# A change to a kernel

A Trainium2 kernel in raw Bass. Each change is traced through the code before it is run; then its result is given, and at the end why.

## The inputs

From the reference program:

~~~python
kernel_name = 'mk_adj_preln_d4_adj_r2_f6c5da'
~~~

The reference program's inputs, by name, type and shape:

~~~text
x: float32 [8, 1024, 128]
adj: int32 [8, 1024, 1024]
L0_gnn_W: float32 [256, 128]
L0_gnn_b: float32 [128]
L1_gnn_W: float32 [128, 128]
L1_gnn_a: float32 [256, 1]
L2_gnn_W: float32 [128, 128]
L2_gnn_a: float32 [1, 256]
L3_gnn_w_rel1: float32 [2, 128, 128]
L3_gnn_w_root1: float32 [128, 128]
L3_gnn_b1: float32 [128]
L3_gnn_w_rel2: float32 [2, 128, 128]
L3_gnn_w_root2: float32 [128, 128]
L3_gnn_b2: float32 [128]
~~~

## The kernel

This version passes the check below. Parts that the changes do not touch are left out, as marked.

~~~python
from contextlib import ExitStack
import concourse.bass as bass
from concourse import mybir
ALU = mybir.AluOpType
ACT = mybir.ActivationFunctionType
AX_X = mybir.AxisListType.X
F32 = mybir.dt.float32
F16 = mybir.dt.float16
BF16 = mybir.dt.bfloat16
I32 = mybir.dt.int32
U32 = mybir.dt.uint32
P = 128
EPS = 1e-5
SLOPE = 0.2
BIG = 9e15
SAMPLES = 25
SLOTS = (25, 25, 18, 14, 12, 11, 9, 8)
FIRST = (0, 25, 50, 68, 0, 12, 25, 34)
FREED = (-2, 0, None, None, 1, None, 2, None)
HALVED = {1: 20, 2: 16, 3: 13}
GROWS = 92
EIGHT = 8
LAST0 = tuple(max(s - EIGHT, 1) for s in SLOTS)
FIRST0 = (64, 0, 81, 17, 23, 27, 30, 31)
FREED0 = (1, 3, 3, 4, 5, 6, 7, 8)
KINDS = SAMPLES + 1
GROUPS = 256
SPREADS = (range(0, 5), range(5, 8))
HALF = 512
ROOT_SEED = 1597463007.0
def gnn_stack(nc, x, adj, L0_gnn_W, L0_gnn_b, L1_gnn_W, L1_gnn_a, L2_gnn_W, L2_gnn_a,
              L3_gnn_w_rel1, L3_gnn_w_root1, L3_gnn_b1, L3_gnn_w_rel2, L3_gnn_w_root2, L3_gnn_b2, out):
    B, N, C = x.shape
    T = N // P
    ROUNDS = -(-SAMPLES // 8)
    assert C == P and T == 8
    with ExitStack() as ctx:
        def sb(name, shape, dt):
            return ctx.enter_context(nc.sbuf_tensor(name, shape, dt))
        def sem(name):
            return ctx.enter_context(nc.semaphore(name))
        h0_rows = [nc.dram_tensor(f"h0_rows{q}", [N + 1, C], F32, kind="Internal").ap() for q in range(2)]
        agg_rows = nc.dram_tensor("agg_rows", [N, C], F32, kind="Internal").ap()
        ident = sb("ident", [P, P], F32)
        ident_bf = sb("ident_bf", [P, P], BF16)
        ones = sb("ones", [P, P], F32)
        ones_bf = sb("ones_bf", [P, P], BF16)
        before_bf = sb("before_bf", [P, P], BF16)
        zero_row = sb("zero_row", [1, C], F32)
        countdown = sb("countdown", [P, N], F16)
        w0 = sb("w0", [P, 2, C], F32)
        b0_row = sb("b0_row", [1, HALF], F32)
        w1 = sb("w1", [P, C], F32)
        w2 = sb("w2", [P, C], F32)
        w1T = sb("w1T", [P, C], F32)
        w2T = sb("w2T", [P, C], F32)
        att_cols = sb("att_cols", [P, 4], F32)
        score_w = sb("score_w", [P, 5, P], F32)
        conv_w = sb("conv_w", [P, 4, C], F32)
# ... lines 60 to 76 left out
        node_key = sb("node_key", [P, T], F16)
        order = [sb(f"order{q}", [P, T, KINDS], U32) for q in range(2)]
        atleast = sb("atleast", [P, T, KINDS + 1], BF16)
        exactly = sb("exactly", [P, T, KINDS], BF16)
        places = sb("places", [P, T, KINDS], F32)
        placed = sb("placed", [P, T], F32)
        position = sb("position", [P, T], F32)
# ... lines 84 to 88 left out
        hn = sb("hn", [P, T, C], F32)
        hT = sb("hT", [P, N], F32)
        aggT = sb("aggT", [P, N], F32)
        lin0 = sb("lin0", [P, N], F32)
        gn = sb("gn", [P, T, C], F32)
        rowneg02 = sb("rowneg02", [P, N], F32)
        colneg = sb("colneg", [P, T], F32)
        degree = sb("degree", [P, T], F32)
        rdegree = sb("rdegree", [P, T], F32)
        tmp = sb("tmp", [P, N], F32)
        att_wide = tmp[:, 0:4 * P].rearrange("p (a c) -> p a c", a=4)
        score = sb("score", [P, 2, N], F32)
        prob = sb("prob", [P, 2, N], F32)
        probT = sb("probT", [P, 2, N], F32)
        negmax = sb("negmax", [P, T], F32)
        total = sb("total", [P, T], F32)
        rtotal = sb("rtotal", [P, T], F32)
        gz = sb("gz", [P, 2, C], F32)
        wide = score[:, :, :].rearrange("p a n -> p (a n)").rearrange("p (t j) -> p t j", t=T)
        eight_order = order[1][:, :, 0:EIGHT]
        eight_best = lin0[:, :].rearrange("p (t c) -> p t c", t=T)
        onehot0 = mask[:, :, :].bitcast(F16)
        parts = score[:, :, :].bitcast(BF16).rearrange("p a n -> p (a n)")[:, 0:3 * N].rearrange("p (a n) -> p a n", a=3)
        ideg = probT[:, 0, :]
        pos = probT[:, 1, :]
        rest = prob[:, 0, :]
        ebuf = prob[:, 1, :]
        hcT = sb("hcT", [P, N], F32)
        stats = sb("stats", [P, 2, T, 6], F32)
        mv = sb("mv", [P, 2, T, 2], F32)
        var = sb("var", [P, 2, T], F32)
        root = sb("root", [P, 2, T], F32)
        shift = sb("shift", [P, 2, T], F32)
        conv_negb = sb("conv_negb", [P, 2], F32)
        half = sb("half", [P, 2, T], F32)
        sq = sb("sq", [P, 2, T], F32)
        psA, psB, psC, psD = [ctx.enter_context(nc.psum_tensor(n, [P, N], F32)) for n in ("psA", "psB", "psC", "psD")]
        sorted_keys = psC[:, HALF:HALF + T * KINDS].rearrange("p (t c) -> p t c", t=T)
        counts = psC[:, 0:T * KINDS].rearrange("p (t c) -> p t c", t=T)
        consts_ready = sem("consts_ready")
        weights_in = sem("weights_in")
        wT_ps = sem("wT_ps")
        wT_sb = sem("wT_sb")
        att_wide_ready = sem("att_wide_ready")
        score_w_ps = sem("score_w_ps")
        score_w_sb = sem("score_w_sb")
        zero_stored = sem("zero_stored")
        sp_turn = sem("sp_turn")
        dve_turn = sem("dve_turn")
        act_turn = sem("act_turn")
        pe_turn = sem("pe_turn")
        pool_turn = sem("pool_turn")
        x_in = sem("x_in")
        adj_in = [sem(f"adj_in{i}") for i in range(2)]
        raw_used = sem("raw_used")
        kinds_sb = sem("kinds_sb")
        x0_in = sem("x0_in")
        norm0_ready = sem("norm0_ready")
        norm_ready = sem("norm_ready")
        h0_ready = sem("h0_ready")
        h0_stored = sem("h0_stored")
        kraw_in = [sem(f"kraw_in{i}") for i in range(3)]
        counted = sem("counted")
        rank_ps = sem("rank_ps")
        onehot_ready = sem("onehot_ready")
        lists_ps = sem("lists_ps")
        lists_ready = sem("lists_ready")
        gathered = [sem(f"gathered{t}") for t in range(T)]
        spare_in = sem("spare_in")
        spare_used = sem("spare_used")
        rest_done = sem("rest_done")
        reduced = sem("reduced")
        agg_scattered = sem("agg_scattered")
        agg_in = sem("agg_in")
        h0T_ps = sem("h0T_ps")
# ... lines 164 to 198 left out
        ideg_ps = sem("ideg_ps")
        ideg_sb = sem("ideg_sb")
        neigh_ps = sem("neigh_ps")
        neighT_sb = sem("neighT_sb")
# ... lines 203 to 211 left out
        def rows_of(g, t):
            return 16 * (EIGHT + LAST0[t] - SLOTS[t]) + 16 * SLOTS[t] * (g + 1)
        COLS = [slice(h * HALF, (h + 1) * HALF) for h in range(N // HALF)]
        TILES = [range(h * T // 2, (h + 1) * T // 2) for h in range(2)]
        block = ctx.enter_context(nc.Block())
        @block.sync
        def _(sp):
            def load_x0(g, q):
                sp.dma_start(h0[q][:, :, :], x_v[g]).then_inc(x0_in, 16)
            def load_x(g, q):
                sp.dma_start(xs[q][:, :, :], x_v[g]).then_inc(x_in, 16)
            def store_h0(g, q):
                sp.wait_ge(h0_ready, g + 1)
                sp.sem_inc(sp_turn, 1)
                sp.dma_start(h0_rows[q][0:N].rearrange("(t p) c -> p t c", p=P), h0[q][:, :, :]).then_inc(h0_stored, 16)
            def load_adj(g, t, first=False):
                if not first:
                    sp.wait_ge(raw_used, 8 * g + t - 1)
                    sp.sem_inc(sp_turn, 1)
                sp.dma_start(raw[:, t % 2, :], adj_v[g, t]).then_inc(adj_in[t % 2], 16)
            def load_kinds(g, t, first=False):
                if not first:
                    sp.wait_ge(kinds_sb, 8 * g + (t - 2 if t >= 3 else (-1, 0, -2)[t]))
                    sp.sem_inc(sp_turn, 1)
                sp.dma_start(kraw[:, t % 3, :], adj_v[g, t]).then_inc(kraw_in[t % 3], 16)
            def load_agg(g, first=False):
                if not first:
                    sp.wait_ge(hnT_ps, 6 * g)
                    sp.sem_inc(sp_turn, 1)
                    sp.wait_ge(rest_ready, 8 * g - 6)
                    sp.sem_inc(sp_turn, 1)
                sp.wait_ge(agg_scattered, 16 * T * (g + 1))
                sp.sem_inc(sp_turn, 1)
                sp.dma_start(hn[:, :, :], agg_rows.rearrange("(t p) c -> p t c", p=P)).then_inc(agg_in, 16)
# ... lines 246 to 265 left out
            ):
                sp.dma_start(dst, src).then_inc(weights_in, 16)
            for r in range(HALF // C):
                sp.dma_start(b0_row[0:1, r * C:(r + 1) * C], L0_gnn_b.rearrange("(a o) -> a o", a=1)).then_inc(weights_in, 16)
            load_x0(1, 1)
# ... lines 271 to 321 left out
        def _(pool):
# ... lines 323 to 335 left out
            nc.gpsimd.memset(atleast[:, :, 0:1], 1.0)
            nc.gpsimd.memset(atleast[:, :, KINDS:KINDS + 1], 0.0)
            nc.gpsimd.iota(node_key[:, :], pattern=[[-P, T]], base=N, channel_multiplier=-1, allow_small_or_imprecise_dtypes=True)
            nc.gpsimd.affine_select(out=before_bf[:, :], in_=ones_bf[:, :], compare_op=ALU.is_gt, fill=0.0, base=0,
# ... lines 340 to 343 left out
            def gather_eight():
                pool.wait_ge(h0_stored, 16)
                pool.sem_inc(pool_turn, 1)
                for h in range(2):
                    pool.wait_ge(eight_ready, h + 1)
                    for t in TILES[h]:
                        for s in range(EIGHT):
                            row = EIGHT * t + s
                            nc.gpsimd.indirect_dma_start(
                                out=gath[:, row * C:(row + 1) * C], out_offset=None, in_=h0_rows[0][:, :],
                                in_offset=bass.IndirectOffsetOnAxis(ap=eight_order[:, t, s:s + 1], axis=0)).then_inc(gathered[t], 16)
            def gather_slot(q, t, s, dst, parts=P):
                return nc.gpsimd.indirect_dma_start(
                    out=dst[0:parts], out_offset=None, in_=h0_rows[q][:, :],
                    in_offset=bass.IndirectOffsetOnAxis(ap=order[q][0:parts, t, s:s + 1], axis=0))
            def scatter_best(g, q, t):
                pool.wait_ge(reduced, 8 * g + t + 1)
                pool.sem_inc(pool_turn, 1)
                nc.gpsimd.indirect_dma_start(
                    out=agg_rows[:, :], out_offset=bass.IndirectOffsetOnAxis(ap=order[q][:, t, SAMPLES:KINDS], axis=0),
                    in_=best[:, t, :], in_offset=None,
                ).then_inc(agg_scattered, 16)
            def gather_tile(g, q, t, first):
                slots = SLOTS[t]
                if first:
                    pool.wait_ge(eight_reduced, FREED0[t])
                elif FREED[t] is not None:
                    pool.wait_ge(reduced, 8 * g + FREED[t])
                pool.sem_inc(pool_turn, 1)
                if first:
                    for s in range(LAST0[t]):
                        row = FIRST0[t] + s
                        gather_slot(q, t, EIGHT + s, gath[:, row * C:(row + 1) * C]).then_inc(gathered[t], 16)
                    if EIGHT + LAST0[t] < SAMPLES:
                        beyond = pool.value_load(order[q][0:1, t, EIGHT + LAST0[t]:EIGHT + LAST0[t] + 1], min_val=0, max_val=N)
                        gather_rest(q, t, g, FIRST0[t], EIGHT + LAST0[t], beyond)
                    if t >= 1:
                        pool.sem_inc(rest_done, 1)
                    return
                for s in range(slots):
                    row = FIRST[t] + s
                    gather_slot(q, t, s, gath[:, row * C:(row + 1) * C],
                                P // 2 if s >= HALVED.get(t, SAMPLES) else P).then_inc(gathered[t], 16)
                if t in HALVED:
                    beyond = pool.value_load(order[q][P // 2:P // 2 + 1, t, HALVED[t]:HALVED[t] + 1], min_val=0, max_val=N)
                    gather_rest(q, t, g, FIRST[t], HALVED[t], beyond)
                if slots < SAMPLES:
                    beyond = pool.value_load(order[q][0:1, t, slots:slots + 1], min_val=0, max_val=N)
                    gather_rest(q, t, g, FIRST[t], slots, beyond)
                if t >= 1:
                    pool.sem_inc(rest_done, 1)
            def gather_rest(q, t, g, row, begin, beyond):
                with pool.If(beyond < N):
                    head = gath[:, row * C:(row + 1) * C]
                    pool.wait_ge(gathered[t], rows_of(g, t))
                    pool.sem_inc(pool_turn, 1)
                    steps = {"n": 0}
                    def link(ins):
                        steps["n"] += 1
                        ins.then_inc(spare_used, 1)
                        pool.wait_ge(spare_used, steps["n"])
                        pool.sem_inc(pool_turn, 1)
                    for s in range(begin, SAMPLES):
                        gather_slot(q, t, s, spare[:, :]).then_inc(spare_in, 16)
                        pool.reg_add(spare_count, spare_count, 16)
                        pool.wait_ge(spare_in, spare_count)
                        pool.sem_inc(pool_turn, 1)
                        link(nc.gpsimd.tensor_tensor(larger[:, :], head, spare[:, :], ALU.subtract))
                        link(nc.gpsimd.tensor_scalar(larger[:, :], larger[:, :], 0.0, None, ALU.is_gt))
                        link(nc.gpsimd.tensor_tensor(head, head, larger[:, :], ALU.mult))
                        link(nc.gpsimd.tensor_scalar(larger[:, :], larger[:, :], -1.0, 1.0, ALU.mult, ALU.add))
                        link(nc.gpsimd.tensor_tensor(spare[:, :], spare[:, :], larger[:, :], ALU.mult))
                        link(nc.gpsimd.tensor_tensor(head, head, spare[:, :], ALU.add))
                    pool.sem_clear(spare_used)
            def gather(g, q, first=False):
                if not first:
                    pool.wait_ge(h0_stored, 16 * g + 16)
                    pool.sem_inc(pool_turn, 1)
                pool.wait_ge(lists_ready, g + 1)
                for t in range(T):
                    gather_tile(g, q, t, first)
                    if 3 <= t < T - 1:
                        scatter_best(g, q, t - 3)
                for t in range(4, T):
                    scatter_best(g, q, t)
            gather_eight()
            gather(0, 0, first=True)
            with pool.Fori(0, (B - 2) // 2) as pair:
                gather(pair * 2 + 1, 1)
                gather(pair * 2 + 2, 0)
            gather(B - 1, 1)
        @block.scalar
        def _(act):
            def projections(g, layer, more=False):
                for h in range(2):
                    act.wait_ge(hnT_ps, 6 * g + 2 * layer + h + 1)
                    nc.scalar.activation(hT[:, COLS[h]], psB[:, COLS[h]], ACT.Relu).then_inc(hT_sb, 1)
                if more:
                    act.wait_ge(half0_ps, g + 2)
                    nc.scalar.copy(lin0[:, :], psA[:, :]).then_inc(half0_sb, 1)
                act.wait_ge(rows_ps, 2 * g + 1 + layer)
                if layer == 1:
                    nc.scalar.mul(rowneg02[:, :], psC[:, :], SLOPE)
                act.wait_ge(columns_ps, 2 * g + 1 + layer)
                nc.scalar.mul(colneg[:, :], psD[:, 0:T], (1.0 - SLOPE, SLOPE - 1.0)[layer]).then_inc(scores_sb, 1)
                if layer == 0:
                    act.wait_ge(scores_sb, 2 * g + 1)
                    act.sem_inc(act_turn, 1)
                    bend(g, 0)
                act.wait_ge(proj_ps, 2 * g + 1 + layer)
                nc.scalar.copy(gn[:, :, :].rearrange("p t c -> p (t c)"), (psB, psA)[layer][:, :]).then_inc(proj_sb, 1)
            def softmax(g, layer, t):
                n = 8 * layer + t
                act.wait_ge(score_ready, 16 * g + n + 1)
                if layer == 0 and t >= 2:
                    act.wait_ge(pv_done, 8 * g + t - 1)
                if layer == 1 and t >= 2:
                    act.wait_ge(probT_ps, 8 * g + t - 1)
                nc.scalar.activation(prob[:, t % 2, :], score[:, t % 2, :], ACT.Exp, bias=negmax[:, t:t + 1],
                                     scale=-1.0, accum_out=total[:, t:t + 1]).then_inc(prob_sb, 1)
            def scale_rows(g, t):
                if t == 0:
                    act.wait_ge(proj_sb, 2 * g + 1)
                if t >= 2:
                    act.wait_ge(pv_done, 8 * g + t - 1)
                act.wait_ge(rtotal_ready, 8 * g + t + 1)
                nc.scalar.activation(gz[:, t % 2, :], gn[:, t, :], ACT.Copy, scale=rtotal[:, t:t + 1]).then_inc(gz_ready, 1)
            def bend(g, t):
                if t >= 2:
                    act.wait_ge(score_ready, 16 * g + t - 1)
                nc.scalar.activation((tmp, hcT)[t % 2][:, :], psC[:, :], ACT.Relu, bias=colneg[:, t:t + 1]).then_inc(bend_sb, 1)
            def move_probT(g, t):
                act.wait_ge(probT_ps, 8 * g + t + 1)
                if t >= 2:
                    act.wait_ge(ctx_done, 8 * g + t - 1)
                nc.scalar.copy(probT[:, t % 2, :], (psB, psD)[t % 2][:, :]).then_inc(probT_sb, 1)
            def copy_kinds(g, t):
                act.wait_ge(kraw_in[t % 3], 16 * ((3, 3, 2)[t % 3] * g + t // 3 + 1))
                nc.scalar.copy(kinds[:, t, :], kraw[:, t % 3, :]).then_inc(kinds_sb, 1)
            def normalise0(g, q):
                for t in range(T):
                    last = nc.scalar.activation(h0[q][:, t, :], h0[q][:, t, :], ACT.Relu, bias=shift[:, 1, t:t + 1],
                                                scale=root[:, 1, t:t + 1])
                last.then_inc(h0_ready, 1)
            def normalise_x(g, q, layer):
                act.wait_ge(norm_ready, 3 * g + layer)
                for h in range(2):
                    for t in TILES[h]:
                        last = nc.scalar.activation(hn[:, t, :], xs[q][:, t, :], ACT.Identity, bias=shift[:, 0, t:t + 1],
                                                    scale=root[:, 0, t:t + 1])
                    last.then_inc(hn_ready, 1)
            def elu(g, n):
                src = psC if n == 0 else psD
                for h in range(2):
                    if n == 0:
                        act.wait_ge(att1_ps, 2 * g + h + 1)
                    else:
                        act.wait_ge(conv_ps, 4 * g + 2 * (n - 1) + h + 1)
                    nc.scalar.activation(ebuf[:, COLS[h]], src[:, COLS[h]], ACT.Relu, scale=-1.0,
                                         bias=0.0 if n == 0 else conv_negb[:, n - 1:n]).then_inc(elu_arg, 1)
                    if n > 0:
                        nc.scalar.activation(pos[:, COLS[h]], src[:, COLS[h]], ACT.Relu, bias=conv_b[:, n - 1:n])
                    act.wait_ge(elu_arg, 6 * g + 2 * n + h + 1)
                    nc.scalar.activation(ebuf[:, COLS[h]], ebuf[:, COLS[h]], ACT.Exp, scale=-1.0).then_inc(elu_sb, 1)
            def split(g, n):
                for h in range(2):
                    if n == 0:
                        act.wait_ge(hn_ready, 6 * g + 4 + h + 1)
                        nc.scalar.activation(parts[:, 0, COLS[h]], hn[:, :, :].rearrange("p t c -> p (t c)")[:, COLS[h]],
                                             ACT.Relu).then_inc(part_sb, 1)
                    else:
                        act.wait_ge(hc_ps, 4 * g + h + 1)
                        nc.scalar.copy(parts[:, 0, COLS[h]], psB[:, COLS[h]]).then_inc(part_sb, 1)
                for k in range(1, 3):
                    for h in range(2):
                        act.wait_ge(rest_ready, 8 * g + 4 * n + 2 * (k - 1) + h + 1)
                        nc.scalar.copy(parts[:, k, COLS[h]], (rest, tmp)[k - 1][:, COLS[h]]).then_inc(part_sb, 1)
            def move_h0T(g):
                act.wait_ge(h0T_ps, g + 1)
                nc.scalar.copy(aggT[:, :], psB[:, :]).then_inc(h0T_sb, 1)
            def move_aggT(g):
                for h in range(2):
                    act.wait_ge(aggT_ps, 2 * g + h + 1)
                    nc.scalar.copy(aggT[:, COLS[h]], psC[:, COLS[h]]).then_inc(aggT_sb, 1)
            def iteration(g, q, left=4):
                if left >= 1:
# ... lines 530 to 538 left out
                for h in range(2):
                    nc.scalar.copy(hT[:, COLS[h]], psB[:, COLS[h]]).then_inc(hT_sb, 1)
                elu(g, 0)
                if left >= 1:
# ... lines 543 to 554 left out
                for h in range(2):
                    act.wait_ge(hnT_ps, 6 * g + 4 + h + 1)
                    nc.scalar.activation(hT[:, COLS[h]], psB[:, COLS[h]], ACT.Relu).then_inc(hT_sb, 1)
                split(g, 0)
                act.wait_ge(ideg_ps, g + 1)
                nc.scalar.copy(ideg, psC[:, :]).then_inc(ideg_sb, 1)
                elu(g, 1)
                split(g, 1)
                if left >= 1:
                    act.wait_ge(mask_ready, 3 * g + 3)
# ... lines 565 to 580 left out
            act.wait_ge(score_w_ps, 1)
            turned = psB[:, 0:HALF].rearrange("p (l a c) -> p l a c", l=2, a=2)
            score_w_v = score_w[:, 0:4, :].rearrange("p (l a) c -> p l a c", l=2)
            nc.scalar.mul(score_w[:, 0, :], turned[:, 0, 0, :], 1.0 - SLOPE)
# ... lines 585 to 600 left out
        def _(dve):
            chain = {"n": 0}
            def step(ins):
                chain["n"] += 1
                ins.then_inc(dve_step, 1)
                return chain["n"]
            def link(ins):
                dve.wait_ge(dve_step, step(ins))
            def settle_links():
                dve.wait_ge(dve_step, chain["n"])
            def restart_links():
                dve.sem_clear(dve_step)
                chain["n"] = 0
                finished.clear()
                last_pass.clear()
                spread_done.clear()
            V = nc.vector
            def flat(a):
                return a.rearrange("p t c -> p (t c)")
            def moments(*sources):
# ... lines 621 to 629 left out
                link(last)
                link(V.tensor_scalar(v, mv[:, w, :, 1], EPS, None, ALU.add))
                V.tensor_scalar(y.bitcast(I32), v.bitcast(I32), -0.5, ROOT_SEED, ALU.mult, ALU.add)
                link(V.tensor_scalar(hv, v, -0.5, None, ALU.mult))
                for _ in range(3):
                    link(V.tensor_tensor(sv, y, y, ALU.mult))
# ... lines 636 to 640 left out
            MAKE = 5
            PASSES = MAKE + 2 * ROUNDS - 1
# ... lines 643 to 676 left out
            def select(g, q, tiles, passes=range(PASSES), first=False):
                for n in passes:
                    for t in tiles:
                        select_pass(g, q, t, n, first)
# ... lines 681 to 701 left out
            def pick_pass(q, t, n):
                keys = found[:, t, 0:min(8 * (n // 2) + 8, SAMPLES), :].rearrange("p s b -> p (s b)")
                eight = slice(8 * (n // 2), 8 * (n // 2) + 8)
                dve.wait_ge(dve_step, spread_done[t])
                if n % 2 == 0:
                    spread_done[t] = step(V.max(top[q][:, t, eight], keys))
                else:
                    spread_done[t] = step(V.match_replace(keys, top[q][:, t, eight], keys, 0.0))
            PICKS = 2 * ROUNDS - 1
            def pick(q, which, passes=range(2 * ROUNDS - 1)):
                for n in passes:
                    for t in SPREADS[which]:
                        pick_pass(q, t, n)
            def list_eight(h):
                w = slice(TILES[h][0], TILES[h][-1] + 1)
                spread(0, TILES[h], EIGHT)
                for t in TILES[h]:
                    dve.wait_ge(dve_step, spread_done[t])
                    last = V.max(top[0][:, t, 0:EIGHT], found[:, t, 0:EIGHT, :].rearrange("p s b -> p (s b)"))
                link(last)
                V.tensor_scalar(eight_order[:, w, :], top[0][:, w, 0:EIGHT], -1.0, float(N), ALU.mult, ALU.add).then_inc(eight_ready, 1)
            def reduce_eight(t):
                dve.wait_ge(gathered[t], 16 * EIGHT)
                dve.sem_inc(dve_turn, 1)
                V.tensor_reduce(out=eight_best[:, t, :],
                                in_=gath[:, EIGHT * t * C:EIGHT * (t + 1) * C].rearrange("p (s c) -> p c s", c=C),
                                axis=AX_X, op=ALU.max).then_inc(eight_reduced, 1)
            def join_eight():
                dve.wait_ge(eight_reduced, T)
                dve.wait_ge(agg_in, 16)
                V.tensor_tensor(flat(hn[:, :, :]), flat(hn[:, :, :]), lin0[:, :], ALU.max).then_inc(eight_joined, 1)
            def classes(g, q):
                dve.wait_ge(dve_step, spread_done[T - 1])
                V.tensor_copy(top[q][:, :, SAMPLES], node_key[:, :])
                link(V.tensor_scalar(atleast[:, :, 1:KINDS], top[q][:, :, 0:SAMPLES], 0.0, None, ALU.is_gt))
                V.tensor_tensor(exactly[:, :, :], atleast[:, :, 0:KINDS], atleast[:, :, 1:KINDS + 1], ALU.subtract).then_inc(counted, 1)
            def place(g):
                dve.wait_ge(rank_ps, g + 1)
                link(V.tensor_tensor(places[:, :, :], counts, exactly[:, :, :], ALU.mult))
                link(V.tensor_reduce(out=placed[:, :], in_=places[:, :, :], axis=AX_X, op=ALU.add))
                return step(V.tensor_scalar(position[:, :], placed[:, :], -1.0, float(N), ALU.mult, ALU.add))
            def mark(placed_at, place_of=onehot):
                dve.wait_ge(dve_step, placed_at)
                for t in range(T):
                    last = V.tensor_scalar(place_of[:, t, :], countdown[:, :], position[:, t:t + 1], None, ALU.is_equal)
                last.then_inc(onehot_ready, 1)
            def list_nodes(g, q):
                dve.wait_ge(lists_ps, g + 1)
                V.tensor_scalar(order[q][:, :, :], sorted_keys, -1.0, float(N), ALU.mult, ALU.add).then_inc(lists_ready, 1)
            def reduce(g, t, first=False):
                begin, count = (FIRST0[t], LAST0[t]) if first else (FIRST[t], SLOTS[t])
                rows = gath[:, begin * C:(begin + count) * C]
                dve.wait_ge(gathered[t], rows_of(g, t))
                if t >= 1:
                    dve.sem_inc(dve_turn, 1)
                    dve.wait_ge(rest_done, 7 * g + t)
                V.tensor_reduce(out=best[:, t, :], in_=rows.rearrange("p (s c) -> p c s", c=C),
                                axis=AX_X, op=ALU.max).then_inc(reduced, 1)
            def head(g, q):
                dve.wait_ge(x0_in, 16 * g + 16)
                moments((1, h0[q])).then_inc(norm0_ready, 1)
            def leaky(g, t):
                if t >= 2:
                    dve.wait_ge(score_ready, 16 * g + 8 + t - 1)
                return step(V.scalar_tensor_tensor(out=(tmp, hcT)[t % 2][:, :], in0=psC[:, :], scalar=colneg[:, t:t + 1],
                                                   in1=rowneg02[:, :], op0=ALU.add, op1=ALU.min))
            def masked(g, layer, t, made=None):
                n = 8 * layer + t
                if n >= 2:
# ... lines 771 to 785 left out
            def attention1(g, q, ahead):
                along = [(first + i % 2, i // 2) for first in (3, 5) for i in range(2 * PASSES)]
                for t in range(T):
                    masked(g, 0, t)
                    if ahead:
                        for tile, n in along[6 * t:6 * t + 6]:
                            select_pass(g + 2, q, tile, n)
                    if t + 1 < T:
                        invert_sum(g, t)
            def attention2(g, q, ahead):
                along = [(7, i) for i in range(PASSES)]
                made = leaky(g, 0)
                for t in range(T):
                    after = leaky(g, t + 1) if t + 1 < T else None
                    masked(g, 1, t, made)
                    made = after
# ... lines 802 to 808 left out
            def invert_sum(g, t):
                dve.wait_ge(prob_sb, 16 * g + t + 1)
                V.reciprocal(rtotal[:, t:t + 1], total[:, t:t + 1]).then_inc(rtotal_ready, 1)
            def split(g, n):
                for h in range(2):
                    dve.wait_ge(part_sb, 12 * g + 6 * n + h + 1)
                    if n == 0:
                        last = V.scalar_tensor_tensor(out=rest[:, COLS[h]], in0=flat(hn[:, :, :])[:, COLS[h]], scalar=0.0,
                                                      in1=parts[:, 0, COLS[h]], op0=ALU.max, op1=ALU.subtract)
                    else:
                        last = V.tensor_tensor(rest[:, COLS[h]], psB[:, COLS[h]], parts[:, 0, COLS[h]], ALU.subtract)
                    last.then_inc(rest_ready, 1)
                for h in range(2):
                    dve.wait_ge(part_sb, 12 * g + 6 * n + 2 + h + 1)
                    V.tensor_tensor(tmp[:, COLS[h]], rest[:, COLS[h]], parts[:, 1, COLS[h]], ALU.subtract).then_inc(rest_ready, 1)
            def divide(g, n):
                if n == 0:
                    dve.wait_ge(ideg_sb, g + 1)
                for h in range(2):
                    dve.wait_ge(neigh_ps, 4 * g + 2 * n + h + 1)
                    V.tensor_tensor(aggT[:, COLS[h]], psA[:, COLS[h]], ideg[:, COLS[h]], ALU.mult).then_inc(neighT_sb, 1)
            def elu(g, n):
                for h in range(2):
                    dve.wait_ge(elu_sb, 6 * g + 2 * n + h + 3)
                    V.scalar_tensor_tensor(out=hcT[:, COLS[h]], in0=ebuf[:, COLS[h]], scalar=-1.0, in1=pos[:, COLS[h]],
                                           op0=ALU.add, op1=ALU.add).then_inc(hc_ready, 1)
            def norm(q, left, coming=False):
                last = moments((0, xs[q]), (1, h0[q])) if coming else moments((0, xs[q]))
                if left >= 1:
                    last.then_inc(norm_ready, 1)
                    return
                link(last)
                for h in range(2):
                    for t in TILES[h]:
                        last = V.tensor_scalar(hn[:, t, :], xs[q][:, t, :], root[:, 0, t:t + 1], shift[:, 0, t:t + 1],
                                               ALU.mult, ALU.add)
                    last.then_inc(hn_ready, 1)
            def iteration(g, q, left=4):
                X = flat(xs[q][:, :, :])
# ... lines 848 to 867 left out
                for h in range(2):
                    dve.wait_ge(elu_arg, 6 * g + h + 1)
                    above.append(step(V.scalar_tensor_tensor(out=X[:, COLS[h]], in0=psC[:, COLS[h]], scalar=0.0,
                                                             in1=X[:, COLS[h]], op0=ALU.max, op1=ALU.add)))
                for h in range(2):
                    dve.wait_ge(dve_step, above[h])
                    dve.wait_ge(elu_sb, 6 * g + h + 1)
                    last = V.scalar_tensor_tensor(out=X[:, COLS[h]], in0=ebuf[:, COLS[h]], scalar=-1.0, in1=X[:, COLS[h]],
                                                  op0=ALU.add, op1=ALU.add)
                link(last)
                if left >= 2:
                    dve.wait_ge(x0_in, 16 * g + 48)
                norm(q, left, coming=left >= 2)
                if left >= 2:
                    spread(q, SPREADS[0])
                    pick(q, 0)
                if left >= 1:
                    reduce(g + 1, 3)
                dve.wait_ge(mask_ready, 3 * g + 2)
                dve.wait_ge(scores_sb, 2 * g + 2)
                attention2(g, q, left >= 2)
                dve.wait_ge(score_ready, 16 * g + 16)
                V.tensor_scalar(flat(mask[:, :, :]), flat(kinds[:, :, :]), 1.0, None, ALU.is_equal).then_inc(mask_ready, 1)
                if left >= 2:
                    classes(g + 2, q)
                if left >= 1:
                    reduce(g + 1, 4)
                dve.wait_ge(prob_sb, 16 * g + 16)
                link(V.reciprocal(rtotal[:, :], total[:, :]))
                dve.wait_ge(ctx_done, 8 * g + T)
                for t in range(T):
                    last = V.scalar_tensor_tensor(out=xs[q][:, t, :], in0=psA[:, t * P:(t + 1) * P],
                                                  scalar=rtotal[:, t:t + 1], in1=xs[q][:, t, :], op0=ALU.mult, op1=ALU.add)
                link(last)
                norm(q, left)
                if left >= 2:
                    placed_at = place(g + 2)
                dve.wait_ge(degree_ps, g + 1)
                link(V.tensor_scalar(degree[:, :], psD[:, T:2 * T], 1.0, None, ALU.max))
                V.reciprocal(rdegree[:, :], degree[:, :]).then_inc(rdegree_ready, 1)
                if left >= 1:
                    reduce(g + 1, 5)
                split(g, 0)
                if left >= 2:
                    mark(placed_at)
                if left >= 2:
                    reduce(g + 1, 6)
                    reduce(g + 1, 7)
                if left >= 3:
                    select(g + 3, o, (0,), range(0, 7))
                divide(g, 0)
                if left >= 2:
                    list_nodes(g + 2, q)
                if left >= 3:
                    select(g + 3, o, (0,), range(7, PASSES))
                elu(g, 0)
                if left >= 3:
                    select(g + 3, o, (1, 2), range(0, 5))
                split(g, 1)
                if left == 1:
                    reduce(g + 1, 6)
                    reduce(g + 1, 7)
                if left >= 3:
                    select(g + 3, o, (1, 2), range(5, PASSES))
                divide(g, 1)
                elu(g, 1)
                for h in range(2):
                    dve.wait_ge(hc_ps, 4 * g + 2 + h + 1)
                    last = V.tensor_tensor(X[:, COLS[h]], psB[:, COLS[h]], X[:, COLS[h]], ALU.add)
                last.then_inc(x_final, 1)
                settle_links()
            dve.sem_inc(x_final, 1)
            dve.wait_ge(consts_ready, 3)
            head(0, 0)
            for h in range(2):
                for t in TILES[h][::2]:
                    select(0, 0, (t, t + 1), range(MAKE + 1), first=True)
                list_eight(h)
            for t in range(0, 6, 2):
                select(0, 0, (t, t + 1), range(MAKE + 1, PASSES), first=True)
                if t >= 2:
                    reduce_eight(t // 2 - 1)
            spread(0, SPREADS[0])
            pick(0, 0)
            reduce_eight(2)
            select(0, 0, (6, 7), range(MAKE + 1, PASSES), first=True)
            reduce_eight(3)
            spread(0, SPREADS[1])
            pick(0, 1)
            dve.wait_ge(weights_in, 16 * 18)
            for a in range(4):
                last = V.tensor_scalar(att_wide[:, a, :], ones[:, :], att_cols[:, a:a + 1], None, ALU.mult)
            last.then_inc(att_wide_ready, 1)
            dve.wait_ge(consts_ready, 4)
            classes(0, 0)
            reduce_eight(4)
            mark(place(0), onehot0)
            list_nodes(0, 0)
            head(1, 1)
            reduce_eight(5)
# ... lines 968 to 981 left out
            reduce(0, 3, first=True)
            mark(place(1), onehot0)
            reduce(0, 4, first=True)
            list_nodes(1, 1)
            for t in range(5, T):
                reduce(0, t, first=True)
# ... lines 988 to 999 left out
        def _(pe):
            def transposes(dst, src, identity):
                for t in range(T):
                    last = nc.tensor.transpose(dst[:, t * P:(t + 1) * P], src[:, t * P:(t + 1) * P], identity)
                return last
            def flat(a):
                return a.rearrange("p t c -> p (t c)")
# ... lines 1007 to 1011 left out
            pe.wait_ge(att_wide_ready, 1)
            nc.tensor.matmul(psB[:, 0:2 * P], w1T[:, :], flat(att_wide[:, 0:2, :]), start=True, stop=True)
            nc.tensor.matmul(psB[:, 2 * P:4 * P], w2[:, :], flat(att_wide[:, 2:4, :]), start=True, stop=True).then_inc(score_w_ps, 1)
            pe.wait_ge(score_w_sb, 1)
            def transpose_half(dst, src, h):
                for t in TILES[h]:
                    last = nc.tensor.transpose(dst[:, t * P:(t + 1) * P], src[:, t * P:(t + 1) * P], ident[:, :])
                return last
            def project(g, layer, more=False):
                weight = (w1, w2T)[layer]
                for h in range(2):
                    pe.wait_ge(hn_ready, 6 * g + 2 * layer + h + 1)
                    transpose_half(psB, flat(hn[:, :, :]), h).then_inc(hnT_ps, 1)
                for h in range(2):
                    pe.wait_ge(hT_sb, 8 * g + 4 * layer + h + 1)
                    last = nc.tensor.matmul(psC[:, COLS[h]], score_w[:, 2 * layer, :], hT[:, COLS[h]], start=True, stop=True)
                last.then_inc(rows_ps, 1)
                for t in range(T):
                    last = nc.tensor.matmul(psD[:, t:t + 1], hT[:, t * P:(t + 1) * P], score_w[:, 2 * layer + 1, 0:1], start=True, stop=True)
                last.then_inc(columns_ps, 1)
                if layer == 0:
                    straight(g, 0)
                if more:
                    pe.wait_ge(half0_sb, g + 1)
                for t in range(T):
                    last = nc.tensor.matmul((psB, psA)[layer][:, t * P:(t + 1) * P], hT[:, t * P:(t + 1) * P], weight[:, :], start=True, stop=True)
                last.then_inc(proj_ps, 1)
            def conv(g, n, lists=None, following=False):
                rootT = (hT, hcT)[n]
                for h in range(2):
                    if n == 0:
                        pe.wait_ge(hT_sb, 8 * g + 6 + h + 1)
                    nc.tensor.matmul(psD[:, COLS[h]], conv_w[:, 2 * n, :], rootT[:, COLS[h]], start=True, stop=False)
                def neighbours(h, k, tiles):
                    for t in tiles:
                        last = nc.tensor.matmul(psA[:, COLS[h]], parts[:, k, t * P:(t + 1) * P], mask[:, t, COLS[h]],
                                                start=(k == 0 and t == 0), stop=(k == 2 and t == T - 1))
                    return last
                for k in range(2):
                    for s in range(2):
                        pe.wait_ge(part_sb, 12 * g + 6 * n + 2 * k + s + 1)
                        neighbours(0, k, TILES[s])
                        neighbours(1, k, TILES[s])
                pe.wait_ge(part_sb, 12 * g + 6 * n + 6)
                for h in range(2):
                    neighbours(h, 2, range(T)).then_inc(neigh_ps, 1)
                if lists is not None:
                    pe.wait_ge(ideg_sb, g + 1)
                    sort_lists(*lists)
                for h in range(2):
                    pe.wait_ge(neighT_sb, 4 * g + 2 * n + h + 1)
                    nc.tensor.matmul(psD[:, COLS[h]], conv_w[:, 2 * n + 1, :], aggT[:, COLS[h]], start=False, stop=True).then_inc(conv_ps, 1)
                if following:
                    nodes_again(g + 1)
                    turn_maxima(g + 1)
                for h in range(2):
                    pe.wait_ge(hc_ready, 4 * g + 2 * n + h + 1)
                    transpose_half(psB, hcT, h).then_inc(hc_ps, 1)
            def straight(g, t):
                line = (psA, psD)[t % 2]
                if t == 0:
                    pe.wait_ge(mask_ready, 3 * g + 1)
                elif t == 1:
                    pe.wait_ge(scores_sb, 2 * g + 1)
                else:
                    pe.wait_ge(score_ready, 16 * g + t - 1)
                for h in range(2):
                    nc.tensor.matmul(line[:, COLS[h]], score_w[:, 4, :], hT[:, COLS[h]], start=True, stop=False, skip_group_check=True)
                for i in range(T):
                    last = nc.tensor.matmul(line[:, i * P:(i + 1) * P], mask[:, i, t * P:(t + 1) * P], ident_bf[:, :],
                                            start=False, stop=True, skip_group_check=True)
                last.then_inc(line_ps, 1)
            def rank(g):
                pe.wait_ge(counted, g + 1)
                nc.tensor.matmul(psC[:, 0:T * KINDS], before_bf[:, :], flat(exactly[:, :, :]), start=True, stop=False,
                                 skip_group_check=True)
                for t in range(T):
                    if t + 1 < T:
                        nc.tensor.matmul(counts[:, t + 1:T, :], ones_bf[:, :],
                                         atleast[:, t:t + 1, 0:KINDS].to_broadcast([P, T - 1 - t, KINDS]),
                                         start=False, stop=False, skip_group_check=True)
                    last = nc.tensor.matmul(counts[:, 0:t + 1, :], ones_bf[:, :],
                                            atleast[:, t:t + 1, 1:KINDS + 1].to_broadcast([P, t + 1, KINDS]),
                                            start=False, stop=(t == T - 1), skip_group_check=True)
                last.then_inc(rank_ps, 1)
            def sort_lists(g, q, place_of=onehot):
                pe.wait_ge(onehot_ready, g + 1)
                for s in range(T):
                    for t in range(T):
                        last = nc.tensor.matmul(sorted_keys[:, s, :], place_of[:, t, s * P:(s + 1) * P], top[q][:, t, 0:KINDS],
                                                start=(t == 0), stop=(t == T - 1))
                last.then_inc(lists_ps, 1)
            def attend(g, t):
                pe.wait_ge(probT_sb, 8 * g + t + 1)
                for j in range(T):
                    last = nc.tensor.matmul(psA[:, t * P:(t + 1) * P], probT[:, t % 2, j * P:(j + 1) * P], gn[:, j, :],
                                            start=(j == 0), stop=(j == T - 1))
                last.then_inc(ctx_done, 1)
            def nodes_part(g, q):
                pe.wait_ge(h0_ready, g + 1)
                transposes(psB, flat(h0[q][:, :, :]), ident[:, :]).then_inc(h0T_ps, 1)
                for h in range(2):
                    nc.tensor.matmul(psA[:, COLS[h]], ones[0:1, :], b0_row[0:1, :], start=True, stop=False, skip_group_check=True)
                pe.wait_ge(h0T_sb, g + 1)
                for t in range(T):
                    rows = slice(t * P, (t + 1) * P)
                    last = nc.tensor.matmul(psA[:, rows], aggT[:, rows], w0[:, 0, :], start=False, stop=False, skip_group_check=True)
                last.then_inc(half0_ps, 1)
            def nodes_again(g):
                pe.wait_ge(half0_sb, g)
                for h in range(2):
                    nc.tensor.matmul(psA[:, COLS[h]], ident[:, :], lin0[:, COLS[h]], start=True, stop=False, skip_group_check=True)
            def turn_maxima(g, first=False):
                if first:
                    pe.wait_ge(eight_joined, 1)
                else:
                    pe.wait_ge(agg_in, 16 * g + 16)
                for h in range(2):
                    transpose_half(psC, flat(hn[:, :, :]), h).then_inc(aggT_ps, 1)
            def maxima_part(g):
                for h in range(2):
                    pe.wait_ge(aggT_sb, 2 * g + h + 1)
                    for t in TILES[h]:
                        rows = slice(t * P, (t + 1) * P)
                        last = nc.tensor.matmul(psA[:, rows], aggT[:, rows], w0[:, 1, :], start=False, stop=True, skip_group_check=True)
                    last.then_inc(lin0_ps, 1)
            def iteration(g, q, left=4):
                project(g, 0)
                straight(g, 1)
                for t in range(T):
# ... lines 1142 to 1144 left out
                    pe.wait_ge(gz_ready, 8 * g + t + 1)
                    for h in range(N // HALF):
                        cols = slice(h * HALF, (h + 1) * HALF)
                        last = nc.tensor.matmul(psB[:, cols], gz[:, t % 2, :], prob[:, t % 2, cols], start=(t == 0), stop=(t == T - 1))
                    last.then_inc(pv_done, 1)
                for h in range(2):
                    pe.wait_ge(hT_sb, 8 * g + 2 + h + 1)
                    transpose_half(psC, hT, h).then_inc(att1_ps, 1)
                if left >= 1:
                    nodes_part(g + 1, 1 - q)
                project(g, 1, more=left >= 1)
                pe.wait_ge(proj_sb, 2 * g + 2)
                for t in range(T):
                    pe.wait_ge(prob_sb, 16 * g + 8 + t + 1)
                    if t >= 2:
                        pe.wait_ge(probT_sb, 8 * g + t - 1)
                    transposes((psB, psD)[t % 2], prob[:, t % 2, :], ident[:, :]).then_inc(probT_ps, 1)
                    if t >= 1:
                        attend(g, t - 1)
                attend(g, T - 1)
                pe.wait_ge(mask_ready, 3 * g + 3)
                for j in range(T):
                    for t in range(T):
                        last = nc.tensor.matmul(psD[:, T + j:T + j + 1], mask[:, t, j * P:(j + 1) * P], ones_bf[:, 0:1],
                                                start=(t == 0), stop=(t == T - 1))
                last.then_inc(degree_ps, 1)
                if left >= 2:
                    rank(g + 2)
                for h in range(2):
                    pe.wait_ge(hn_ready, 6 * g + 4 + h + 1)
                    transpose_half(psB, flat(hn[:, :, :]), h).then_inc(hnT_ps, 1)
                pe.wait_ge(rdegree_ready, g + 1)
                for j in range(T):
                    last = nc.tensor.matmul(psC[:, j * P:(j + 1) * P], rdegree[:, j:j + 1].to_broadcast([P, P]), ident[:, :],
                                            start=True, stop=True)
                last.then_inc(ideg_ps, 1)
                conv(g, 0, (g + 2, q) if left >= 2 else None)
                if left >= 2:
                    pe.wait_ge(lists_ready, g + 3)
                conv(g, 1, following=left >= 1)
                if left >= 1:
                    maxima_part(g + 1)
            pe.wait_ge(consts_ready, 4)
            rank(0)
            sort_lists(0, 0, onehot0)
            nodes_part(0, 0)
            rank(1)
            sort_lists(1, 1, onehot0)
            pe.wait_ge(lists_ready, 2)
            turn_maxima(0, first=True)
            maxima_part(0)
            with pe.Fori(0, (B - 4) // 2) as pair:
                for q in range(2):
                    iteration(pair * 2 + q, q)
            for g in range(B - 4, B):
                iteration(g, g % 2, left=B - 1 - g)
_INS = ['x', 'adj', 'L0_gnn_W', 'L0_gnn_b', 'L1_gnn_W', 'L1_gnn_a', 'L2_gnn_W', 'L2_gnn_a', 'L3_gnn_w_rel1',
        'L3_gnn_w_root1', 'L3_gnn_b1', 'L3_gnn_w_rel2', 'L3_gnn_w_root2', 'L3_gnn_b2']
_OUTS = [((8, 1024, 128), 'float32')]
def kernel(**inputs):
    import numpy as _np
    import concourse.bacc as _bacc
    from concourse import mybir as _mybir
    from concourse.bass_utils import run_bass_kernel_spmd as _run
    nc = _bacc.Bacc("TRN2", target_bir_lowering=False, num_devices=1)
    arrays, args = {}, []
    for name in _INS:
        a = _np.ascontiguousarray(inputs[name])
        arrays[f"in_{name}_dram"] = a
        args.append(nc.dram_tensor(f"in_{name}_dram", a.shape, _mybir.dt.from_np(a.dtype), kind="ExternalInput").ap())
    for i, (shape, dtype) in enumerate(_OUTS):
        dt = _mybir.dt.from_np(_np.dtype(dtype))
        args.append(nc.dram_tensor(f"out_{i}_dram", shape, dt, kind="ExternalOutput").ap())
    gnn_stack(nc, *args)
    r = _run(nc, [arrays], core_ids=[0])
    return r.results[0]["out_0_dram"]
~~~

## The check

Each version is built for the chip and then run in the instruction-level simulator with its race detector on. The run must end, and the outputs must be finite and agree with the reference within bounds. A version can fail by a data race, a semaphore race, a deadlock, NaN or inf, wrong values, a read of memory that it has not written, or a refusal by the build. The simulator fills memory that was never written with NaN and refuses most reads of bytes that still belong to an earlier tile.

## Change 1, to the kernel above

~~~diff
--- before.py
+++ after.py
@@ -123,7 +123,7 @@
         half = sb("half", [P, 2, T], F32)
         sq = sb("sq", [P, 2, T], F32)
         psA, psB, psC, psD = [ctx.enter_context(nc.psum_tensor(n, [P, N], F32)) for n in ("psA", "psB", "psC", "psD")]
-        sorted_keys = psC[:, HALF:HALF + T * KINDS].rearrange("p (t c) -> p t c", t=T)
+        sorted_keys = psB[:, HALF:HALF + T * KINDS].rearrange("p (t c) -> p t c", t=T)
         counts = psC[:, 0:T * KINDS].rearrange("p (t c) -> p t c", t=T)
         consts_ready = sem("consts_ready")
         weights_in = sem("weights_in")
@@ -905,19 +905,19 @@
                 dve.wait_ge(degree_ps, g + 1)
                 link(V.tensor_scalar(degree[:, :], psD[:, T:2 * T], 1.0, None, ALU.max))
                 V.reciprocal(rdegree[:, :], degree[:, :]).then_inc(rdegree_ready, 1)
-                if left >= 1:
-                    reduce(g + 1, 5)
-                split(g, 0)
                 if left >= 2:
                     mark(placed_at)
+                split(g, 0)
+                if left >= 1:
+                    reduce(g + 1, 5)
+                if left >= 2:
+                    list_nodes(g + 2, q)
                 if left >= 2:
                     reduce(g + 1, 6)
                     reduce(g + 1, 7)
                 if left >= 3:
                     select(g + 3, o, (0,), range(0, 7))
                 divide(g, 0)
-                if left >= 2:
-                    list_nodes(g + 2, q)
                 if left >= 3:
                     select(g + 3, o, (0,), range(7, PASSES))
                 elu(g, 0)
@@ -1052,15 +1052,16 @@
                         pe.wait_ge(part_sb, 12 * g + 6 * n + 2 * k + s + 1)
                         neighbours(0, k, TILES[s])
                         neighbours(1, k, TILES[s])
+                    if k == 0 and lists is not None:
+                        sort_lists(*lists)
                 pe.wait_ge(part_sb, 12 * g + 6 * n + 6)
                 for h in range(2):
                     neighbours(h, 2, range(T)).then_inc(neigh_ps, 1)
-                if lists is not None:
-                    pe.wait_ge(ideg_sb, g + 1)
-                    sort_lists(*lists)
                 for h in range(2):
                     pe.wait_ge(neighT_sb, 4 * g + 2 * n + h + 1)
                     nc.tensor.matmul(psD[:, COLS[h]], conv_w[:, 2 * n + 1, :], aggT[:, COLS[h]], start=False, stop=True).then_inc(conv_ps, 1)
+                if lists is not None:
+                    pe.wait_ge(lists_ready, g + 3)
                 if following:
                     nodes_again(g + 1)
                     turn_maxima(g + 1)
@@ -1179,8 +1180,6 @@
                                             start=True, stop=True)
                 last.then_inc(ideg_ps, 1)
                 conv(g, 0, (g + 2, q) if left >= 2 else None)
-                if left >= 2:
-                    pe.wait_ge(lists_ready, g + 3)
                 conv(g, 1, following=left >= 1)
                 if left >= 1:
                     maxima_part(g + 1)
~~~

### Trace

1. The hunks in order.
 - `sorted_keys` moves from `psC[:, 512:720]` to `psB[:, 512:720]`, which is 208 fp32 in the second 2 KiB bank of psB; `counts` stays in psC's first bank.
 - DVE iteration: `mark(placed_at)` goes before `split(g, 0)`, `reduce(g + 1, 5)` after it, and `list_nodes(g + 2, q)` before reduces 6 and 7 and before `divide(g, 0)`.
 - PE `conv`: `sort_lists(*lists)` goes after the k=0 neighbours. The `ideg_sb` wait goes away, and a `lists_ready` wait of g+3 appears after the `conv_ps` matmuls.
 - PE `iteration`: the old `lists_ready` wait between the two convs goes.

2. Is `sorted_keys` in psB legal? Columns 512 to 719 start at byte 2048 and end at 2880, so each matmul of 26 columns stays in one bank. The groups over s run one after another, each with `start=(t == 0)`, so no partial sum is open when another start clears bits. The operand is fine in form.

3. Steady state, before the write: does sort_lists overwrite psB while ACT still reads it? The last psB contents are the hn transposes (`hnT_ps` 6g+5, 6g+6), read by the ACT Relu into hT. With n=0 `conv` opens with `pe.wait_ge(hT_sb, 8 * g + 6 + h + 1)`, up to 8g+8, and an iteration makes eight `hT_sb` increments. Both halves have been read. ACT and DVE `split(g, 0)` read hn, not psB. Closed.

4. Steady state, after the write: the next PE write of psB is `transpose_half(psB, hcT, h)`. The new `pe.wait_ge(lists_ready, g + 3)` stands before it in conv 0, and list g+2 makes increment g+3. The read by list_nodes is covered.

5. Removed `ideg_sb` wait: it protected psC, which still holds ideg's source. sort_lists no longer writes psC. The next psC write is `turn_maxima` in conv 1, behind `neighT_sb`, whose producer `divide(g, 0)` waits for `ideg_sb` first. Ordering survives through DVE.

6. Can the reordered DVE deadlock? At g=0, `mark` needs rank_ps 3, given before conv. DVE `split(0, 0)` needs part_sb 1 to 4 from ACT, which needs hn_ready and rest_ready, none of it from PE's sort. PE reaches sort_lists after part_sb 2 and waits for onehot_ready 3, already coming from `mark`. Then `list_nodes` gets lists_ps 3. `reduce(1, 5)` depends on the Pool gather, and `FREED[5]` is None. Scatters before tile 7 ask for at most reduced 8(g+1)+4, given by reduces 0 to 3. No cycle appears. The definition of `onehot` is in left-out lines, so what it may alias is not judged.

7. `order[q]` written earlier: its previous users, gather and scatter of g, finished before agg g was loaded; Pool is then using `order[1-q]`. Nothing collides.

8. Does any other place use sort_lists? The PE prologue does: `rank(0)`, `sort_lists(0, 0, onehot0)`, `nodes_part(0, 0)`, `rank(1)`, `sort_lists(1, 1, onehot0)`, then `pe.wait_ge(lists_ready, 2)`. sort_lists(0) now fills psB 512 to 719 and raises lists_ps to 1. DVE `list_nodes(0, 0)` reads those columns after that.

9. What holds `nodes_part(0, 0)`? Its first line is `pe.wait_ge(h0_ready, 1)`, then `transposes(psB, ...)` over all eight blocks; t=4 and t=5 write columns 512 to 767. h0_ready 1 is old by then: the gathers wait for `h0_stored`, which follows it, and DVE's `reduce_eight(4)`, which needs gathered rows, precedes `mark(place(0), onehot0)`. So PE goes straight on.

10. Does a later line close it? `lists_ready` 2 is awaited only after sort_lists(1). The `h0T_sb` wait comes after the transposes and concerns ACT's copy. Nothing orders DVE's read of psB 512:720 before the PE transposes into it. In psC the same keys were untouched by nodes_part. The Trainium skill's PSUM page says the engines are not arbitrated: a TensorE write and a VectorE read in the same bank and quadrant collide and must be guarded by semaphore.

11. sort_lists(1) itself is safe: PE has waited for `h0T_sb` by then, and onehot_ready 2 comes after list_nodes(0, 0) on DVE.

12. Weighing: the loop is guarded, while the prologue has an unordered write against a read of one bank, on every schedule. Wrong order values could follow, but the race detector should meet the unordered pair first. Forecast: a data race between `list_nodes(0, 0)` and the transposes of `nodes_part(0, 0)`.

Verdict before the run: it fails with a data race (chance of passing: 4 in 100).

### Result

The version failed with a data race.

~~~text
PsumBankConflict: PSUM bank conflict (core 0): DVE READ(psB) and the earlier PE WRITE(psB) both use PSUM bank 3, partitions 0-31, and nothing orders them: the earlier instruction is PE instruction #92 and engine DVE is only synchronized with PE instructions through #84.
Prior Instruction I-19268 :  PE Matmult out=[dt.float32@psB_set+896:[[1024, 128], [1, 128]]] in=[dt.float32@ident_set:[[128, 128], [1, 128]], dt.float32@h0_0_set+896:[[1024, 128], [1, 128]]] start_tensor_calc=True stop_tensor_calc=True is_transpose=True tile_size=(128, 128) tile_position=(0, 0)  update:S[h0T_ps]++1
Current Instruction I-14620 : DVE TensorScalarPtr wait:S[lists_ps]>=1 out=[dt.uint32@order0_set:[[208, 128], [1, 208]]] in=[dt.float32@psB_set+512:[[1024, 128], [1, 208]], -1, 1024] op0=AluOpType.mult reverse0=False op1=AluOpType.add reverse1=False apply_transpose=False is_tensor_scalar_addr=False is_scalar_tensor_tensor=False is_tensor_tensor_scan=False negate_second_output=False  update:S[lists_ready]++1
~~~

## Trying a fix

Steps 9 and 10 found this: `lists_ps` >= 1 marks `list_nodes(0, 0)` reading psB from column 512; PE #92, writing column 896 of the same bank 3, is a transpose of `nodes_part(0, 0)`. DVE knows PE only through #84. A `lists_ready` wait of 1 is missing.

~~~diff
--- before.py
+++ after.py
@@ -1187,4 +1187,5 @@
             rank(0)
             sort_lists(0, 0, onehot0)
+            pe.wait_ge(lists_ready, 1)
             nodes_part(0, 0)
             rank(1)
~~~

`list_nodes(0, 0)` raises `lists_ready` after its read and needs only `lists_ps` 1, raised before the new wait, so no cycle forms. The second increment follows `sort_lists(1, 1, onehot0)`, itself behind the wait, so the count is safe. Later psB reuse in the prologue and loop is guarded. The remaining risk is the earlier `mark` and `sort_lists` in the loop, because what `onehot` shares bytes with lies in left-out lines. Chance of passing: 85 in 100.

The patched version passed the check.

The pass confirms that one `lists_ready` wait of 1 orders the prologue's transposes behind `list_nodes(0, 0)`, and that the loop's new order holds in the simulator; the patched version was not run on a chip. The patch cures the fault and keeps the whole change. It gives up the overlap of that read with `nodes_part(0, 0)`, including its transposes into psB's other bank. What `onehot` aliases stays unknown from the printed lines.

## Why change 1 failed

PSUM needs an order between a TensorE write and a VectorE read per bank and quadrant, not per address; this is the rule of the PSUM page of the Trainium skill. Before the change the keys lay in psC, which `nodes_part` never writes, so awaiting `lists_ready` 2 before `turn_maxima` was early enough.

A chip is exposed too: by that page such a pair collides when the two accesses coincide, with an error and wrong data, and the t=4 and t=5 writes could replace keys.

The trace in hindsight. The forecast was right. Steps 8 to 10 decided it and hold: the second caller of `sort_lists`, the early `h0_ready`, and `lists_ready` 2 awaited too late. Recounted: 8 times 26 is 208, columns 512 to 719; bytes 2048 to 2880 with an exclusive end; list g+2 gives increment g+3. Step 3's eight `hT_sb` increments stand in printed lines, two each in both layers of `projections`, before `elu(g, 0)` and after the third `hnT_ps` pair; the calls of `projections` are left out. Step 6 left `onehot` unjudged. The failing run did not settle the loop; the pass of the patched version bears out steps 3 to 7 as to races and deadlock in the simulator.

To carry over. When a PSUM result moves to another tensor, trace every caller of its producer, the prologue included, and find what orders the result's reader before the next access by another engine to any address in the same bank and quadrant.
